# A change to a kernel

A Trainium2 kernel in raw Bass. Each change is traced through the code before it is run; then its result is given, and at the end why.

## The inputs

From the reference program:

~~~python
kernel_name = 'mk_lm_tower_d1_tok_ids1024_r4_8096b7'
~~~

The reference program's inputs, by name, type and shape:

~~~text
x: int32 [32, 128]
L0_tok_emb_W: float32 [256, 64]
L0_tok_emb_b: float32 [256]
L0_tok_Wq: float32 [256, 256]
L0_tok_bq: float32 [256]
L0_tok_Wk: float32 [256, 256]
L0_tok_bk: float32 [256]
L0_tok_Wv: float32 [256, 256]
L0_tok_bv: float32 [256]
L0_tok_Wo: float32 [256, 256]
L0_tok_bo: float32 [256]
L0_attn_Wq: float32 [256, 256]
L0_attn_Wk: float32 [256, 256]
L0_attn_Wv: float32 [256, 256]
L0_attn_Wbeta: float32 [256, 16]
L0_attn_Wg: float32 [256, 256]
L0_attn_Wout: float32 [256, 256]
L0_attn_ln_g: float32 [256]
L0_attn_ln_b: float32 [256]
L0_ffn_gate_w: float32 [32, 256]
L0_ffn_gate_b: float32 [32]
L0_ffn_w1: float32 [32, 257, 1024]
L0_ffn_w2: float32 [32, 1025, 256]
~~~

## The kernel

This version passes the check below. Parts that the changes do not touch are left out, as marked.

~~~python
import concourse.bass as bass
from concourse import mybir
from contextlib import ExitStack
F32 = mybir.dt.float32
I32 = mybir.dt.int32
ALU = mybir.AluOpType
ACT = mybir.ActivationFunctionType
AX = mybir.AxisListType
P = 128
B, T = 32, 128
E, C = 256, 64
H, D = 16, 16
X, HID, TOPK = 32, 1024, 8
KT = E // P
PAIRS = B // 2
HP = H // 2
GB = P // H
# ... lines 18 to 21 left out
EPS = 1e-5
BIG = 1e30
START = 16
class Chain:
    def __init__(self, eng, sem):
        self.eng, self.sem, self.base, self.k, self.i, self.per, self.first = eng, sem, 0, 0, None, 0, 0
    def value(self):
        if self.i is None:
            return self.base + self.k
        return self.i * self.per + (self.base + self.k - self.first * self.per)
    def link(self, ins):
        self.k += 1
        ins.then_inc(self.sem, 1)
        self.eng.wait_ge(self.sem, self.value())
    def enter(self, i, per, first=0):
        self.base, self.k, self.i, self.per, self.first = self.base + self.k, 0, i, per, first
    def leave(self, end):
        assert self.k == self.per, (self.k, self.per)
        self.base, self.k, self.i = self.base + (end - self.first) * self.per, 0, None
def tower(nc, a, out):
    with ExitStack() as life:
        sems = {}
        fresh = []
        def sem(name):
            assert name not in sems, name
            sems[name] = life.enter_context(nc.semaphore(name))
            if "chain" not in name:
                fresh.append(sems[name])
            return sems[name]
        def sb(ctx, name, shape, dt=F32, side=None):
            return ctx.enter_context(nc.sbuf_tensor(name, shape, dt, **({"side": side} if side else {})))
        def pb(ctx, name, width):
            return ctx.enter_context(nc.psum_tensor(name, [P, width], F32))
        def start(sp):
            for s in fresh:
                sp.sem_inc(s, START)
            fresh.clear()
        m = {"start": start}
# ... lines 60 to 66 stand in the diff
        m["h_tab"] = sb(tables, "h_tab", [P, PAIRS, E], side="right")
        m["g_tab"] = sb(tables, "g_tab", [P, PAIRS, E], side="right")
        m["onehot"] = sb(tables, "onehot", [P, PAIRS, T], side="right")
        m["ao"] = sb(tables, "ao", [P, QB, KT, T], side="right")
        m["gq"] = sb(tables, "gq", [P, 2, E], side="right")
        m["sel"] = sb(tables, "sel", [P, 4, 32], side="right")
        for name, shape in (("cnt", [P, PAIRS]), ("stats6", [P, PAIRS, 6]), ("same_half", [P, P])):
            m[name] = sb(tables, name, shape, side="right")
        with ExitStack() as front:
            token_attention(nc, a, m, sem, lambda n, s, d=F32: sb(front, n, s, d))
        held = life.enter_context(ExitStack())
        m["tab"] = sb(held, "tab", [P, PAIRS, 4, E])
        with ExitStack() as front:
            recurrent_inputs(nc, a, m, sem, lambda n, s, d=F32: sb(front, n, s, d))
        with ExitStack() as mid:
            recurrence(nc, a, m, sem, lambda n, s, d=F32: sb(mid, n, s, d), lambda n, w: pb(mid, n, w))
        held.close()
        for name, shape in (("h2", [P, B, E]), ("picked", [P, QUADS, T]), ("merged", [P, KT, X, B]),
                            ("b1_sb", [X, HID]), ("b2_sb", [X, E])):
            m[name] = sb(life, name, shape)
        weights = life.enter_context(ExitStack())
        m["w1_sb"] = [sb(weights, "w1_sb0", [P, QB, KT, HID])]
        m["w2_sb"] = [sb(weights, "w2_sb0", [P, QB, HT, E])]
        with ExitStack() as mid:
# ... lines 91 to 95 left out
        with ExitStack() as last:
            experts(nc, a, m, sem, lambda n, s, d=F32: sb(last, n, s, d))
        weights.close()
        combine(nc, m, sem, out)
def row_statistics(nc, ch, six, mean, var, tmp, eps):
    nc.vector.tensor_tensor(tmp, six[:, :, 1], six[:, :, 4], ALU.subtract)
    nc.vector.tensor_tensor(mean, six[:, :, 1], six[:, :, 4], ALU.add)
    ch.link(nc.vector.tensor_tensor(var, six[:, :, 2], six[:, :, 5], ALU.add))
    nc.vector.scalar_tensor_tensor(tmp, tmp, 0.25, tmp, ALU.mult, ALU.mult)
# ... lines 105 to 117 stand in the diff
    ident, onehot, h_tab = m["ident"], m["onehot"], m["h_tab"]
    emb_w = sb("emb_w", [P, KT, C])
    emb_bc = sb("emb_bc", [P, KT])
    w_nat = sb("w_nat", [P, 4, KT, E])
    w_t = sb("w_t", [P, 4, KT, E])
    bqk = sb("bqk", [P, 2, KT])
    bv_b, bo_b = sb("bv_b", [P, E]), sb("bo_b", [P, E])
    tok = sb("tok", [P, PAIRS, T], I32)
    cid = sb("cid", [P, 1])
    col_head = sb("col_head", [P, GB])
    row_half = sb("row_half", [P, 2])
    ident64 = sb("ident64", [P, C])
    cnt, stats6, same_half = m["cnt"], m["stats6"], m["same_half"]
    cnt1, absent = sb("cnt1", [P, PAIRS]), sb("absent", [P, PAIRS])
    log_diag = sb("log_diag", [P, PAIRS, C])
    logc = sb("logc", [P, PAIRS, C])
    emb_t = sb("emb_t", [P, KT, P])
    q_t = sb("q_t", [P, KT, P])
    k_t = sb("k_t", [P, KT, C])
    k_heads = sb("k_heads", [P, KT, GB, C])
    v_tab = sb("v_tab", [P, E])
    v_pair = sb("v_pair", [P, HP, 2 * D + 2])
    base = sb("base", [P, E])
    score = sb("score", [P, H, C])
    with ExitStack() as ctx:
        ps = [ctx.enter_context(nc.psum_tensor(f"s_ps{i}", [P, 512], F32)) for i in range(8)]
        block = ctx.enter_context(nc.Block())
# ... lines 145 to 151 left out
        def _(sp):
            m["start"](sp)
            for s in range(2):
                src = a["x"].rearrange("(r s) t -> s r t", s=2)[s]
                sp.dma_start(tok[s * C:(s + 1) * C], src.partition_broadcast(C)).then_inc(ld_x, 16)
            for n, w in enumerate(("L0_tok_Wq", "L0_tok_Wk", "L0_tok_Wv", "L0_tok_Wo")):
                sp.dma_start(w_nat[:, n], a[w].rearrange("(k p) i -> p k i", p=P)).then_inc(ld_w, 16)
        @block.scalar
        def _(act):
            act.dma_start(emb_w[:], a["L0_tok_emb_W"].rearrange("(k p) c -> p k c", p=P)).then_inc(ld_e, 16)
            act.dma_start(emb_bc[:], a["L0_tok_emb_b"].rearrange("(k p) -> p k", p=P), allow_slow_non_contiguous=True).then_inc(ld_e, 16)
            act.dma_start(bqk[:, 0], a["L0_tok_bq"].rearrange("(k p) -> p k", p=P), allow_slow_non_contiguous=True).then_inc(ld_e, 16)
            act.dma_start(bqk[:, 1], a["L0_tok_bk"].rearrange("(k p) -> p k", p=P), allow_slow_non_contiguous=True).then_inc(ld_e, 16)
            act.dma_start(bv_b[:], bcast_rows(a["L0_tok_bv"])).then_inc(ld_e, 16)
            act.dma_start(bo_b[:], bcast_rows(a["L0_tok_bo"])).then_inc(ld_e, 16)
            for n in range(4):
                act.wait_ge(w_tp, START + n + 1)
                nc.scalar.copy(w_t[:, n], ps[n][:].rearrange("p (k o) -> p k o", k=KT)).then_inc(w_cp, 1)
            act.wait_ge(c1_ok, START + 1)
            nc.scalar.activation(cnt1[:], cnt1[:], ACT.Ln).then_inc(ln_ok, 1)
            for k in range(KT):
                act.wait_ge(s_mm, START + k + 1)
                nc.scalar.copy(score[:, k * GB:(k + 1) * GB], ps[2 + k][:].rearrange("p (h c) -> p h c", c=C))
            for k in range(2):
                act.wait_ge(c_mm, START + k + 1)
                nc.scalar.copy(logc[:, k * PAIRS // 2:(k + 1) * PAIRS // 2], ps[6 + k][:].rearrange("p (r c) -> p r c", c=C))
        @block.gpsimd
        def _(pool):
            pch = Chain(pool, sem("p_chain0"))
            pch.link(nc.gpsimd.memset(ident[:], 0.0))
            pch.link(nc.gpsimd.affine_select(out=ident[:], in_=ident[:], compare_op=ALU.not_equal, fill=1.0,
                                             base=0, pattern=[[-1, P]], channel_multiplier=1))
# ... lines 184 to 191 left out
            pch.link(nc.gpsimd.affine_select(out=col_head[:], in_=col_head[:], compare_op=ALU.is_ge, fill=0.0,
                                             base=0, pattern=[[-D, GB]], channel_multiplier=1))
            pch.link(nc.gpsimd.affine_select(out=col_head[:], in_=col_head[:], compare_op=ALU.is_ge, fill=0.0,
                                             base=D - 1, pattern=[[D, GB]], channel_multiplier=-1))
# ... lines 196 to 201 left out
            nc.gpsimd.tensor_tensor(ident64[:], ident[:, 0:C], ident[:, C:P], ALU.add).then_inc(masks, 1)
        @block.vector
        def _(dve):
# ... lines 205 to 215 left out
            nc.vector.tensor_scalar(cnt1[:], cnt[:], 1.0, None, ALU.max).then_inc(c1_ok, 1)
# ... lines 217 to 231 left out
            nc.vector.tensor_tensor(log_diag[:], ident64[:].unsqueeze(1).broadcast_to([P, PAIRS, C]),
                                    cnt1[:].unsqueeze(2).broadcast_to([P, PAIRS, C]), ALU.mult).then_inc(c_dg, 1)
# ... lines 234 to 242 left out
        def _(pe):
            pe.wait_ge(masks, START + 1)
            for n in range(4):
                pe.wait_ge(ld_w, START + 16 * 4)
                for ki in range(KT):
                    for ko in range(KT):
                        last = nc.tensor.transpose(ps[n][:, ki * E + ko * P:ki * E + (ko + 1) * P],
                                                   w_nat[:, n, ko, ki * P:(ki + 1) * P], ident[:])
# ... lines 251 to 253 left out
            for ko in range(KT):
                for ki in range(KT):
                    nc.tensor.matmul(ps[4][:, ko * P:(ko + 1) * P], w_t[:, 0, ki, ko * P:(ko + 1) * P], emb_t[:, ki],
                                     start=ki == 0, stop=ki == KT - 1)
            for ko in range(KT):
                for ki in range(KT):
                    last = nc.tensor.matmul(ps[4][:, 2 * P + ko * C:2 * P + (ko + 1) * C],
# ... lines 261 to 263 left out
            for ki in range(KT):
                nc.tensor.matmul(ps[5][:, 0:E], emb_t[:, ki], w_t[:, 2, ki], start=ki == 0, stop=ki == KT - 1)
            for k in range(KT):
                last = nc.tensor.transpose(ps[5][:, E + k * P:E + (k + 1) * P], emb_t[:, k], ident[:])
# ... lines 268 to 270 left out
            for k in range(KT):
                nc.tensor.matmul(ps[2 + k][:], q_t[:, k], k_heads[:, k].rearrange("p h c -> p (h c)"),
                                 start=True, stop=True).then_inc(s_mm, 1)
            pe.wait_ge(c_dg, START + 1)
            for k in range(2):
                nc.tensor.matmul(ps[6 + k][:], same_half[:],
                                 log_diag[:, k * PAIRS // 2:(k + 1) * PAIRS // 2].rearrange("p r c -> p (r c)"),
                                 start=True, stop=True).then_inc(c_mm, 1)
    with ExitStack() as ctx:
        def sbx(n, s):
            return ctx.enter_context(nc.sbuf_tensor(n, s, F32))
        logit = [sbx(f"logit{i}", [P, H, C]) for i in range(2)]
        prob = [sbx(f"prob{i}", [P, H * C]) for i in range(2)]
        prob_t = [sbx(f"prob_t{i}", [P, HP, P]) for i in range(2)]
        top = [sbx(f"top{i}", [P, H]) for i in range(2)]
        rden = [sbx(f"rden{i}", [P, HP, 2]) for i in range(2)]
        cx = [sbx(f"cx{i}", [P, E]) for i in range(2)]
        cx_t = [sbx(f"cx_t{i}", [P, KT, P]) for i in range(2)]
        bn = [sbx(f"bn{i}", [P, 6]) for i in range(2)]
        yrow = [sbx(f"yrow{i}", [P, E]) for i in range(2)]
        ps_t = [ctx.enter_context(nc.psum_tensor(f"ps_t{i}", [P, HP * P], F32)) for i in range(2)]
        ps_c = [ctx.enter_context(nc.psum_tensor(f"ps_c{i}", [P, 512], F32)) for i in range(2)]
        ps_y = [ctx.enter_context(nc.psum_tensor(f"ps_y{i}", [P, 512], F32)) for i in range(2)]
        block = ctx.enter_context(nc.Block())
        def par(name):
            return [sem(f"{name}{i}") for i in range(2)]
        lg_ok, ex_ok, pt_mm, pt_ok, cx_mm, cx_ok, ct_mm, ct_ok, y_mm, y_ok = (
            par(n) for n in ("lg_ok", "ex_ok", "pt_mm", "pt_ok", "cx_mm", "cx_ok", "ct_mm", "ct_ok", "y_mm", "y_ok"))
        sc_ok = par("sc_ok")
        TURNS = PAIRS // 2
        @block.sync
        def _(sp):
            m["start"](sp)
        @block.gpsimd
        def _(pool):
            with nc.gpsimd.Fori(0, TURNS) as i:
                for s in range(2):
                    pool.wait_ge(ex_ok[s], START + i)
                    nc.gpsimd.tensor_tensor(logit[s][:], score[:],
                                            logc[:, bass.ds(2 * i + s, 1)].broadcast_to([P, H, C]), ALU.add)\
                        .then_inc(sc_ok[s], 1)
        @block.vector
        def _(dve):
            ch = Chain(dve, sem("v_chain1"))
            def softmax_input(i, s):
                dve.wait_ge(sc_ok[s], START + i + 1)
                ch.link(nc.vector.reduce_max(top[s][:], logit[s][:], AX.X))
                nc.vector.tensor_tensor(logit[s][:], logit[s][:], top[s][:].unsqueeze(2).broadcast_to([P, H, C]),
                                        ALU.subtract).then_inc(lg_ok[s], 1)
            def finish(i, s):
                dve.wait_ge(cx_mm[s], START + i + 1)
                c = ps_c[s][:, 0:HP * (2 * D + 2)].rearrange("p (g n) -> p g n", g=HP)
                ch.link(nc.vector.reciprocal(rden[s][:], c[:, :, 2 * D:]))
                nc.vector.tensor_tensor(cx[s][:].rearrange("p (g s d) -> p g s d", s=2, d=D),
                                        c[:, :, 0:2 * D].rearrange("p g (s d) -> p g s d", d=D),
                                        rden[s][:].unsqueeze(3).broadcast_to([P, HP, 2, D]),
                                        ALU.mult).then_inc(cx_ok[s], 1)
            def output(i, s, r):
                dve.wait_ge(y_mm[s], START + i + 1)
                ch.link(nc.vector.tensor_tensor(yrow[s][:], ps_y[s][:, E:2 * E], base[:], ALU.add))
                ch.link(nc.vector.bn_stats(bn[s][:], yrow[s][:]))
                nc.vector.tensor_copy(stats6[:, bass.ds(r, 1)], bn[s][:].unsqueeze(1))
                nc.vector.tensor_copy(h_tab[:, bass.ds(r, 1)], yrow[s][:].unsqueeze(1)).then_inc(y_ok[s], 1)
            def step(t, new=True, older=True):
                if new:
                    softmax_input(t, 0)
                if older:
                    for s in range(2):
                        finish(t - 2, s)
                if new:
                    softmax_input(t, 1)
                if older:
                    for s in range(2):
# ... lines 344 to 346 left out
            with nc.vector.Fori(2, TURNS) as t:
                ch.enter(t, 2 * 4, 2)
# ... lines 349 to 353 left out
        def _(act):
# ... lines 355 to 359 left out
            def copy_prob(i, s):
                act.wait_ge(pt_mm[s], START + i + 1)
                act.wait_ge(cx_mm[s], START + i)
                nc.scalar.copy(prob_t[s][:].rearrange("p g c -> p (g c)"), ps_t[s][:]).then_inc(pt_ok[s], 1)
            def copy_context(i, s):
                act.wait_ge(ct_mm[s], START + i + 1)
                act.wait_ge(y_mm[s], START + i)
                nc.scalar.copy(cx_t[s][:].rearrange("p k c -> p (k c)"), ps_y[s][:, 0:E]).then_inc(ct_ok[s], 1)
            def step(t, new=True, old=True, older=True):
                if old:
# ... lines 370 to 386 left out
        def _(pe):
# ... lines 388 to 393 left out
            def context(i, s):
                pe.wait_ge(pt_ok[s], START + i + 1)
                pe.wait_ge(cx_ok[s], START + i)
                n = 2 * D + 2
# ... lines 398 to 401 left out
            def transpose_context(i, s):
                pe.wait_ge(cx_ok[s], START + i + 1)
                pe.wait_ge(y_ok[s], START + i)
                for k in range(KT):
                    last = nc.tensor.transpose(ps_y[s][:, k * P:(k + 1) * P], cx[s][:, k * P:(k + 1) * P], ident[:])
                last.then_inc(ct_mm[s], 1)
            def project(i, s):
                pe.wait_ge(ct_ok[s], START + i + 1)
                for k in range(KT):
                    last = nc.tensor.matmul(ps_y[s][:, E:2 * E], cx_t[s][:, k], w_t[:, 3, k],
                                            start=k == 0, stop=k == KT - 1)
                last.then_inc(y_mm[s], 1)
            def step(t, new=True, old=True):
                for s in range(2):
                    if old:
# ... lines 417 to 419 left out
                if old:
# ... lines 421 to 424 left out
            step(0, old=False)
            with nc.tensor.Fori(1, TURNS) as t:
                step(t)
            step(TURNS, new=False)
UN = 8
UNITS = PAIRS * UN
TV = 2 * PAIRS
HB = E // KT // D
# ... lines 433 to 537 stand in the diff
                                        beta[s][:].unsqueeze(2).broadcast_to([P, H, D]), ALU.mult).then_inc(tb_ok[s], 1)
            def step(t, new=True, old=True):
# ... lines 540 to 553 stand in the diff
        @block.scalar
# ... lines 555 to 596 stand in the diff
                        project(t - 1, s)
                    if new:
                        transpose_rows(t, s)
            step(0, old=False)
# ... lines 601 to 609 stand in the diff
            i, n = i + 1, n - 2 * UN
        while n < 0:
            i, n = i - 1, n + 2 * UN
        self.i, self.n = i, n
        self.u = 2 * UN * i + n
        self.pair, self.s = 2 * i + n // UN, n // UN
        self.v = 4 * i + n // 4
        self.k, self.block = n // 4 % 2, n % 4
        self.first = n % UN == 0
def recurrence(nc, a, m, sem, sb, pb):
    ident, onehot, tab, sel, rec_out = m["ident"], m["onehot"], m["tab"], m["sel"], m["rec_out"]
    xtab = [sb(f"xtab{i}", [P, D, P]) for i in range(2)]
    utab = [sb(f"utab{i}", [P, D, P]) for i in range(2)]
    hot = [sb(f"hot{i}", [P, T]) for i in range(2)]
    q_st = [sb(f"q_st{i}", [P, E]) for i in range(2)]
    q_pos = [sb(f"q_pos{i}", [P, 2, KT, T]) for i in range(2)]
    fac = [sb(f"fac{i}", [P, UT]) for i in range(2)]
    state = [sb(f"state{i}", [P, UT]) for i in range(4)]
    read = [sb(f"read{i}", [P, 2, IB, T]) for i in range(2)]
    osb = [sb(f"osb{i}", [P, 2, T]) for i in range(2)]
    ps_x = pb("ps_xf", UT)
# ... lines 631 to 633 left out
    TURNS = PAIRS // 2
    with ExitStack() as ctx:
        block = ctx.enter_context(nc.Block())
# ... lines 637 to 643 left out
        def _(sp):
            m["start"](sp)
            dst = rec_out.rearrange("(r b) (k m i) t -> r k i m b t", b=2, k=KT, i=IB)
            def store(i, w):
                v = 4 * i + w
                sp.wait_ge(oe_ok, START + v + 1)
                for ii in range(IB):
                    sp.dma_start(dst[bass.ds(2 * i + w // 2, 1), w % 2, ii].rearrange("o m b t -> (o m) b t"),
                                 osb[w % 2][32 * ii:32 * ii + 32]).then_inc(o_st[w % 2], 16)
            load_output_constants(sp, a, m, o_w)
            for w in range(4):
                store(0, w)
            for k in range(KT):
                sp.wait_ge(o_st[k], START + 64 * 2)
            load_quad(sp, m, 0)
            with nc.sync.Fori(1, TURNS) as i:
                for w in range(4):
                    store(i, w)
        @block.gpsimd
        def _(pool):
# ... lines 664 to 672 left out
            def late_updates(i, n):
# ... lines 674 to 677 left out
                nc.gpsimd.tensor_tensor(out, feat, k_feat.rearrange("p (h j) -> p h j", j=D).unsqueeze(1)
                                        .broadcast_to([P, D // 2, HB, D]), ALU.mult).then_inc(t_pool, 1)
# ... lines 680 to 689 left out
        def _(act):
            def statics(i, n):
# ... lines 692 to 696 left out
                nc.scalar.copy(q_st[x.s][:].unsqueeze(1), tab[:, bass.ds(x.pair, 1), 0]).then_inc(st_ok, 1)
# ... lines 698 to 703 left out
            def factors(i, n):
# ... lines 705 to 707 left out
                nc.scalar.activation(fac[n % 2][:].rearrange("p (n t) -> p n t", t=T)[:, :, 1:],
                                     ps_x[:].rearrange("p (n t) -> p n t", t=T)[:, :, 1:],
                                     ACT.Copy, bias=1.0, scale=-1.0).then_inc(a_ok, 1)
# ... lines 711 to 736 left out
        def _(dve):
            ch = Chain(dve, sem("v_chain4"))
            def tables(i, n, piece):
# ... lines 740 to 744 left out
                nc.vector.tensor_tensor(out, feat, ps_k[:, x.k * P:(x.k + 1) * P]
                                        .rearrange("p (h j) -> p h j", j=D).unsqueeze(1)
                                        .broadcast_to([P, D // 2, HB, D]), ALU.mult).then_inc(t_dve, 1)
# ... lines 748 to 767 left out
        def _(pe):
# ... lines 769 to 845 left out
def load_output_constants(eng, a, m, done):
# ... lines 847 to 850 left out
    for j in range(QB):
        eng.dma_start(m["gb"][j * X:(j + 1) * X], a["L0_ffn_gate_b"].unsqueeze(1)).then_inc(done, 16)
def load_quad(eng, m, i):
    eng.dma_start(m["ao"][:].rearrange("p j k t -> p (j k) t"),
                  m["rec_out"][bass.ds(QB * i, QB)].rearrange("b (k p) t -> p (b k) t", p=P)).then_inc(m["o_ld"], 16)
def recurrent_outputs(nc, a, m, sem, sb, replace_tables):
    ident, onehot, h_tab, g_tab, mhalf = m["ident"], m["onehot"], m["h_tab"], m["g_tab"], m["mhalf"]
# ... lines 858 to 863 left out
    bn = sb("bn_q", [P, QB, 6])
# ... lines 865 to 882 left out
    with ExitStack() as ctx:
# ... lines 884 to 897 left out
        pch, ch = Chain(nc.gpsimd, sem("p_chain1")), Chain(nc.vector, sem("v_chain5"))
        def sync_program(sp, tail):
# ... lines 900 to 906 left out
            for k in range(KT):
                sp.wait_ge(o_st[k], START + 64 * PAIRS)
# ... lines 909 to 920 left out
        def scalar_head(act):
            act.wait_ge(o_gwt, START + 1)
            nc.scalar.copy(gw_t[:], ps_z[:, 0, 0:KT * X].rearrange("p (k x) -> p k x", k=KT)).then_inc(o_gwt_ok, 1)
            act.wait_ge(hot_zero, START + 1)
        def scalar_program(act, tail):
# ... lines 926 to 933 left out
            def copy_picks(i):
                act.wait_ge(o_pt, START + i + 1)
                nc.scalar.copy(pm_t[:], ps_g[:, 1, 0:P]).then_inc(o_ptok, 1)
# ... lines 937 to 946 left out
            def copy_h2(i):
                for h in range(2):
                    act.wait_ge(o_h, START + 2 * i + h + 1)
                    nc.scalar.copy(h2[:, bass.ds(QB * i + 2 * h, 2)], ps_h[:, 2 * h:2 * h + 2]).then_inc(o_hc, 1)
# ... lines 951 to 953 left out
            def entries(i):
# ... lines 955 to 959 left out
                nc.scalar.copy(hq[:], h_tab[:, bass.ds(2 * i, 2)]).then_inc(o_hot, 1)
# ... lines 961 to 986 left out
        def gpsimd_program(pool, tail):
            def root(n, i):
                pool.wait_ge(o_bn[n], START + i + 1)
                nc.gpsimd.tensor_tensor(rs[:, n], ve[:, n], mhalf[:, 0:QB], ALU.pow).then_inc(o_pow[n], 1)
            def scale(i):
# ... lines 992 to 995 left out
            def keep_picks(i):
                pool.wait_ge(o_pm, START + i + 1)
                nc.gpsimd.tensor_copy(picked[:, bass.ds(i, 1)], pm[:].unsqueeze(1)).then_inc(o_pmc, 1)
# ... lines 999 to 1017 left out
        def vector_program(dve, tail):
            def statistics(src, n, i):
# ... lines 1020 to 1024 left out
                row_statistics(nc, ch, bn[:], mean[:, n], ve[:, n], tmp[:], EPS).then_inc(o_bn[n], 1)
# ... lines 1026 to 1035 left out
            def gate(i):
                dve.wait_ge(o_gt, START + i + 1)
                dve.wait_ge(o_zs, START + i + 1)
                nc.vector.tensor_tensor(z[:], z[:], ps_g[:], ALU.mult).then_inc(o_z, 1)
# ... lines 1040 to 1047 left out
            def softmax_input(i):
                dve.wait_ge(o_lg, START + i + 1)
                ch.link(nc.vector.tensor_scalar(lg[:], ps_g[:, 0, 0:T], gb[:, 0:1], None, ALU.add))
                nc.vector.tensor_reduce(nmx[:], lg[:], AX.X, ALU.max, negate=True).then_inc(o_nm, 1)
            def pick(i):
# ... lines 1053 to 1061 left out
                nc.vector.scalar_tensor_tensor(pm[:], rep[:], 0.0, pr[:], ALU.is_lt, ALU.mult).then_inc(o_pm, 1)
# ... lines 1063 to 1092 left out
        def tensor_program(pe, tail):
# ... lines 1094 to 1138 left out
            def merge(i):
                pe.wait_ge(o_pm, START + i + 1)
                nc.tensor.transpose(ps_g[:, 1, 0:P], pm[:], ident[:]).then_inc(o_pt, 1)
# ... lines 1142 to 1172 left out
        for tail in (False, True):
            if tail:
                replace_tables()
            with nc.Block() as block:
                @block.sync
                def _(sp):
                    sync_program(sp, tail)
                @block.scalar
                def _(act):
                    scalar_program(act, tail)
                @block.gpsimd
                def _(pool):
                    gpsimd_program(pool, tail)
                @block.vector
                def _(dve):
                    vector_program(dve, tail)
                @block.tensor
                def _(pe):
                    tensor_program(pe, tail)
# ... lines 1192 to 1194 left out
def load_w1(eng, a, x, h, dst, done):
    eng.dma_start(dst[:, :, h],
                  a["L0_ffn_w1"][bass.ds(x, QB), 0:E].rearrange("x (p k) n -> k p x n", k=KT)[h]).then_inc(done[h], 16)
# ... lines 1198 to 1202 left out
def experts(nc, a, m, sem, sb):
    ident, merged, exp_out = m["ident"], m["merged"], m["exp_out"]
# ... lines 1205 to 1210 left out
    with ExitStack() as ctx:
# ... lines 1212 to 1214 left out
        block = ctx.enter_context(nc.Block())
# ... lines 1216 to 1218 left out
        TURNS = X // QB // 2
        @block.scalar
        def _(act):
            def operands(i, s):
                q = 2 * i + s
                act.wait_ge(l2[s], START + 2 * i)
                nc.scalar.copy(mq[s][:], merged[:, :, bass.ds(QB * q, QB)])
                nc.scalar.copy(sel[s][:], ident[0:X, bass.ds(QB * q, QB)].unsqueeze(2)
                               .broadcast_to([X, QB, B])).then_inc(mq_ok, 1)
            def hidden(i, s):
                act.wait_ge(l1[s], START + 2 * i + 2)
                act.wait_ge(ht, START + 4 * i + 2 * s)
                nc.scalar.activation(hg[:], ps_1[s][:], ACT.Gelu).then_inc(gl, 1)
            operands(0, 0)
            operands(0, 1)
            with nc.scalar.Fori(0, TURNS - 1) as i:
                for s in range(2):
                    hidden(i, s)
                    operands(i + 1, s)
            for s in range(2):
                hidden(TURNS - 1, s)
        @block.sync
        def _(sp):
            m["start"](sp)
            def store(q):
                sp.wait_ge(eo_ok, START + q + 1)
                sp.dma_start(exp_out[:, bass.ds(QB * q, QB)].rearrange("b x e -> x b e"),
                             eo[:, bass.ds(q, 1)].rearrange("p i e -> p (i e)")).then_inc(eo_st, 16)
# ... lines 1247 to 1268 left out
        def _(dve):
            with nc.vector.Fori(0, TURNS) as i:
                for s in range(2):
                    dve.wait_ge(l2[1 - s], START + 2 * i + 2 * s)
                    for h in range(2):
                        dve.wait_ge(ht, START + 4 * i + 2 * s + h + 1)
                        half = slice(h * HT // 2, (h + 1) * HT // 2)
                        nc.vector.tensor_copy(h_t[:, half], ps_t[:, half]).then_inc(htok, 1)
                    dve.wait_ge(l2[s], START + 2 * i + 2)
                    nc.vector.tensor_copy(eo[:, bass.ds(2 * i + s, 1)], ps_2[s][:, 0:E].unsqueeze(1)).then_inc(eo_ok, 1)
        @block.tensor
        def _(pe):
# ... lines 1281 to 1330 left out
def combine(nc, m, sem, out):
    h2, picked, exp_out = m["h2"], m["picked"], m["exp_out"]
    with ExitStack() as ctx:
        def sbx(n, s):
            return ctx.enter_context(nc.sbuf_tensor(n, s, F32))
# ... lines 1336 to 1340 left out
        block = ctx.enter_context(nc.Block())
        def par(name):
            return [sem(f"{name}{i}") for i in range(2)]
        f_mm, f_add, f_out = (par(n) for n in ("z_mm", "z_add", "z_out"))
        f_ld = sem("z_ld")
        TURNS = QUADS // 2
        @block.sync
        def _(sp):
            m["start"](sp)
            src = exp_out.rearrange("(q j) x e -> (j x) q e", j=QB)
            for h in range(2):
                quads = slice(h * QUADS // 2, (h + 1) * QUADS // 2)
                sp.dma_start(oq[:, quads], src[:, quads]).then_inc(f_ld, 16)
                sp.wait_ge(f_ld, START + 16 * (h + 1))
        @block.tensor
        def _(pe):
            for q in range(QUADS):
                i, s = divmod(q, 2)
                if q % (QUADS // 2) == 0:
                    pe.wait_ge(f_ld, START + (32 if q else 16))
                pe.wait_ge(f_add[s], START + i)
                for j in range(QB):
                    rows = slice(j * X, (j + 1) * X)
                    last = nc.tensor.matmul(psx[s][j][:, 0:E], picked[rows, q], oq[rows, q], start=True, stop=True)
                last.then_inc(f_mm[s], 1)
        @block.vector
        def _(dve):
            with nc.vector.Fori(0, TURNS) as i:
                for s in range(2):
                    dve.wait_ge(f_mm[s], START + i + 1)
                    dve.wait_ge(f_out[s], START + 16 * i)
                    for j in range(QB):
                        last = nc.vector.tensor_tensor(res[s][:, bass.ds(j, 1)], psx[s][j][:, 0:E].unsqueeze(1),
                                                       h2[:, bass.ds(2 * QB * i + QB * s + j, 1)], ALU.add)
                    last.then_inc(f_add[s], 1)
        @block.scalar
        def _(act):
            dst = out.rearrange("(q j) t e -> q t j e", j=QB)
            with nc.scalar.Fori(0, TURNS) as i:
                for s in range(2):
                    act.wait_ge(f_add[s], START + i + 1)
                    act.dma_start(dst[bass.ds(2 * i + s, 1)].rearrange("q t j e -> (q t) j e"), res[s][:])\
                        .then_inc(f_out[s], 16)
            for s in range(2):
                act.wait_ge(f_out[s], START + 16 * TURNS)
# ... lines 1386 to 1404 left out
~~~

## The check

Each version is built for the chip and then run in the instruction-level simulator with its race detector on. The run must end, and the outputs must be finite and agree with the reference within bounds. A version can fail by a data race, a semaphore race, a deadlock, NaN or inf, wrong values, a read of memory that it has not written, or a refusal by the build. The simulator fills memory that was never written with NaN and refuses most reads of bytes that still belong to an earlier tile.

## Change 1, to the kernel above

~~~diff
--- before.py
+++ after.py
@@ -60,7 +60,7 @@
         m["rec_out"] = nc.dram_tensor("rec_out", [B, E, T], F32, kind="Internal").ap()
         m["exp_out"] = nc.dram_tensor("exp_out", [B, X, E], F32, kind="Internal").ap()
         m["ident"] = sb(life, "ident", [P, P])
-        m["mhalf"] = sb(life, "mhalf", [P, PAIRS])
+        m["mhalf"] = sb(life, "mhalf", [P, 2 * PAIRS])
         for name, shape in (("w_out", [P, KT, E]), ("lng", [P, E]), ("lnb", [P, E]), ("gw", [X, E]), ("gb", [P, 1])):
             m[name] = sb(life, name, shape)
         tables = life.enter_context(ExitStack())
@@ -105,13 +105,6 @@
     nc.vector.tensor_scalar(mean, mean, 0.5, None, ALU.mult)
     ch.link(nc.vector.tensor_scalar(var, var, 1.0 / E, eps, ALU.mult, ALU.add))
     return nc.vector.tensor_tensor(var, var, tmp, ALU.add)
-def inverse_root(nc, ch, x, y, t):
-    ch.link(nc.vector.tensor_scalar(t.bitcast(I32), x.bitcast(I32), 1, None, ALU.logical_shift_right))
-    ch.link(nc.vector.tensor_scalar(y.bitcast(I32), t.bitcast(I32), -1.0, float(0x5F3759DF), ALU.mult, ALU.add))
-    for _ in range(3):
-        ch.link(nc.vector.scalar_tensor_tensor(t, y, -0.5, y, ALU.mult, ALU.mult))
-        ch.link(nc.vector.tensor_tensor(t, t, x, ALU.mult))
-        ch.link(nc.vector.scalar_tensor_tensor(y, t, 1.5, y, ALU.add, ALU.mult))
 def bcast_rows(vec, parts=P):
     return vec.partition_broadcast(parts)
 def token_attention(nc, a, m, sem, sb):
@@ -433,105 +426,99 @@
 IB = 4
 UT = 2 * IB * T
 def recurrent_inputs(nc, a, m, sem, sb):
-    ident, h_tab, g_tab = m["ident"], m["h_tab"], m["g_tab"]
+    ident, h_tab, g_tab, mhalf = m["ident"], m["h_tab"], m["g_tab"], m["mhalf"]
     cnt, stats6, same_half, tab = m["cnt"], m["stats6"], m["same_half"], m["tab"]
     w_all = sb("w_all", [P, KT, NPROJ])
     wn = sb("wn", [P, PAIRS])
     wm = sb("wm", [P, 2, PAIRS])
     dm = sb("dm", [P, PAIRS])
+    ex2 = sb("ex2", [P, PAIRS])
     mean_row, var_row = sb("mean_row", [P, PAIRS]), sb("var_row", [P, PAIRS])
-    ex2 = sb("ex2", [P, PAIRS])
     mean_b = sb("mean_b", [P, PAIRS])
-    varb = sb("varb", [P, PAIRS])
-    rstd_b = sb("rstd_b", [P, PAIRS])
-    mean_1 = sb("mean_1", [P, PAIRS])
-    var1 = sb("var1", [P, PAIRS])
-    rstd_1 = sb("rstd_1", [P, PAIRS])
+    varb = sb("varb", [P, 2, PAIRS])
+    rstd = sb("rstd", [P, 2, PAIRS])
+    shift_b = sb("shift_b", [P, PAIRS])
     with ExitStack() as ctx:
-        ps = ctx.enter_context(nc.psum_tensor("st_ps", [P, 2, 512], F32))
+        def sbx(n, s):
+            return ctx.enter_context(nc.sbuf_tensor(n, s, F32))
+        x1 = [sbx(f"x1_{i}", [P, E]) for i in range(2)]
+        x1_t = [sbx(f"x1_t{i}", [P, KT, P]) for i in range(2)]
+        sq = [sbx(f"sq{i}", [P, 2 * H, D]) for i in range(2)]
+        norm2 = [sbx(f"norm2_{i}", [P, 2 * H]) for i in range(2)]
+        rnorm = [sbx(f"rnorm{i}", [P, 2 * H]) for i in range(2)]
+        beta = [sbx(f"beta{i}", [P, H]) for i in range(2)]
+        sig = [sbx(f"sig{i}", [P, E]) for i in range(2)]
+        ps = [ctx.enter_context(nc.psum_tensor(f"st_ps{i}", [P, 512], F32)) for i in range(2)]
+        ps_x = [ctx.enter_context(nc.psum_tensor(f"ps_x{i}", [P, 512], F32)) for i in range(2)]
+        ps_qk = [ctx.enter_context(nc.psum_tensor(f"ps_qk{i}", [P, 2 * E], F32)) for i in range(2)]
+        ps_vg = [ctx.enter_context(nc.psum_tensor(f"ps_vg{i}", [P, 2 * E], F32)) for i in range(2)]
         block = ctx.enter_context(nc.Block())
-        ld_a, w_ok, sum_mm = (sem(n) for n in ("ld_a", "w_ok", "sum_mm"))
+        def par(name):
+            return [sem(f"{name}{i}") for i in range(2)]
+        ld_a, w_ok, sum_mm, var_ok, std_ok, sh_ok = (
+            sem(n) for n in ("ld_a", "w_ok", "sum_mm", "var_ok", "std_ok", "sh_ok"))
+        x_ok, xt_mm, xt_ok, qk_mm, vg_mm, sq_ok, bt_ok, sg_ok, nm_ok, rn_ok, vg_free, tb_ok = (
+            par(n) for n in ("x_ok", "xt_mm", "xt_ok", "qk_mm", "vg_mm", "sq_ok", "bt_ok", "sg_ok", "nm_ok", "rn_ok",
+                             "vg_free", "tb_ok"))
+        TURNS = PAIRS // 2
         @block.sync
         def _(sp):
             m["start"](sp)
             for n, w in enumerate(("L0_attn_Wq", "L0_attn_Wk", "L0_attn_Wv", "L0_attn_Wg")):
                 sp.dma_start(w_all[:, :, n * E:(n + 1) * E], a[w].rearrange("(k p) o -> p k o", p=P)).then_inc(ld_a, 16)
             sp.dma_start(w_all[:, :, 4 * E:], a["L0_attn_Wbeta"].rearrange("(k p) o -> p k o", p=P)).then_inc(ld_a, 16)
-            sp.wait_ge(ld_a, START + 16 * 5)
+        @block.gpsimd
+        def _(pool):
+            pool.wait_ge(var_ok, START + 1)
+            nc.gpsimd.tensor_tensor(rstd[:], varb[:], mhalf[:].rearrange("p (n r) -> p n r", n=2), ALU.pow)\
+                .then_inc(std_ok, 1)
+            def roots(i, s):
+                pool.wait_ge(nm_ok[s], START + i + 1)
+                pool.wait_ge(tb_ok[s], START + i)
+                nc.gpsimd.tensor_tensor(rnorm[s][:], norm2[s][:], mhalf[:], ALU.pow).then_inc(rn_ok[s], 1)
+            with nc.gpsimd.Fori(0, TURNS) as i:
+                for s in range(2):
+                    roots(i, s)
         @block.vector
         def _(dve):
-            ch = Chain(dve, sem("v_chain2"))
+            ch = Chain(dve, sem("v_chain3"))
             mean_r, var_r = mean_row[:], var_row[:]
+            nc.vector.tensor_scalar(wn[:], cnt[:], 1.0 / T, None, ALU.mult)
             ch.link(row_statistics(nc, ch, stats6[:], mean_r, var_r, dm[:], 0.0))
-            ch.link(nc.vector.tensor_scalar(wn[:], cnt[:], 1.0 / T, None, ALU.mult))
             nc.vector.tensor_tensor(wm[:, 0], wn[:], mean_r, ALU.mult).then_inc(w_ok, 1)
             dve.wait_ge(sum_mm, START + 1)
-            ch.link(nc.vector.tensor_copy(mean_b[:], ps[:, 0, 0:PAIRS]))
-            ch.link(nc.vector.tensor_tensor(dm[:], mean_r, mean_b[:], ALU.subtract))
+            ch.link(nc.vector.tensor_tensor(dm[:], mean_r, ps[0][:, 0:PAIRS], ALU.subtract))
             ch.link(nc.vector.tensor_tensor(ex2[:], dm[:], dm[:], ALU.mult))
             ch.link(nc.vector.tensor_tensor(ex2[:], ex2[:], var_r, ALU.add))
             nc.vector.tensor_tensor(wm[:, 1], wn[:], ex2[:], ALU.mult).then_inc(w_ok, 1)
+            nc.vector.tensor_copy(mean_b[:], ps[0][:, 0:PAIRS])
             dve.wait_ge(sum_mm, START + 2)
-            ch.link(nc.vector.tensor_scalar(varb[:], ps[:, 1, 0:PAIRS], EPS, None, ALU.add))
-            inverse_root(nc, ch, varb[:], rstd_b[:], ex2[:])
-            ch.link(nc.vector.tensor_tensor(mean_1[:], dm[:], rstd_b[:], ALU.mult))
-            ch.link(nc.vector.tensor_tensor(var1[:], var_r, rstd_b[:], ALU.mult))
-            ch.link(nc.vector.tensor_tensor(var1[:], var1[:], rstd_b[:], ALU.mult))
-            ch.link(nc.vector.tensor_scalar(var1[:], var1[:], EPS, None, ALU.add))
-            inverse_root(nc, ch, var1[:], rstd_1[:], ex2[:])
-        @block.tensor
-        def _(pe):
-            for n in range(2):
-                pe.wait_ge(w_ok, START + n + 1)
-                nc.tensor.matmul(ps[:, n, 0:PAIRS], same_half[:], wm[:, n], start=True, stop=True).then_inc(sum_mm, 1)
-    with ExitStack() as ctx:
-        def sbx(n, s):
-            return ctx.enter_context(nc.sbuf_tensor(n, s, F32))
-        x1 = [sbx(f"x1_{i}", [P, E]) for i in range(2)]
-        x1_t = [sbx(f"x1_t{i}", [P, KT, P]) for i in range(2)]
-        raw = [sbx(f"raw{i}", [P, 2 * E]) for i in range(2)]
-        sq = [sbx(f"sq{i}", [P, 2 * H, D]) for i in range(2)]
-        norm2 = [sbx(f"norm2_{i}", [P, 2 * H]) for i in range(2)]
-        newton = [sbx(f"newton{i}", [P, 2 * H]) for i in range(2)]
-        rnorm = [sbx(f"rnorm{i}", [P, 2 * H]) for i in range(2)]
-        beta = [sbx(f"beta{i}", [P, H]) for i in range(2)]
-        sig = [sbx(f"sig{i}", [P, E]) for i in range(2)]
-        ps_x = [ctx.enter_context(nc.psum_tensor(f"ps_x{i}", [P, 512], F32)) for i in range(2)]
-        ps_qk = ctx.enter_context(nc.psum_tensor("ps_qk", [P, 2 * E], F32))
-        ps_vg = ctx.enter_context(nc.psum_tensor("ps_vg", [P, 2 * E], F32))
-        block = ctx.enter_context(nc.Block())
-        def par(name):
-            return [sem(f"{name}{i}") for i in range(2)]
-        x_ok, xt_mm, xt_ok, pj_mm, sq_ok, sg_ok, tb_ok = (
-            par(n) for n in ("x_ok", "xt_mm", "xt_ok", "pj_mm", "sq_ok", "sg_ok", "tb_ok"))
-        vg_free = par("vg_free")
-        TURNS = PAIRS // 2
-        @block.vector
-        def _(dve):
-            ch = Chain(dve, sem("v_chain3"))
+            ch.link(nc.vector.tensor_scalar(varb[:, 0], ps[1][:, 0:PAIRS], EPS, None, ALU.add))
+            nc.vector.scalar_tensor_tensor(varb[:, 1], varb[:, 0], EPS, var_r, ALU.mult, ALU.add).then_inc(var_ok, 1)
+            dve.wait_ge(std_ok, START + 1)
+            nc.vector.scalar_tensor_tensor(shift_b[:], mean_b[:], -1.0, rstd[:, 0], ALU.mult, ALU.mult)\
+                .then_inc(sh_ok, 1)
             def rows(i, s, r):
-                h = h_tab[:, bass.ds(r, 1)]
-                ch.link(nc.vector.tensor_scalar(h, h, mean_b[:, bass.ds(r, 1)], rstd_b[:, bass.ds(r, 1)],
-                                                ALU.subtract, ALU.mult))
                 dve.wait_ge(xt_mm[s], START + i)
-                nc.vector.tensor_scalar(x1[s][:].unsqueeze(1), h, mean_1[:, bass.ds(r, 1)], rstd_1[:, bass.ds(r, 1)],
-                                        ALU.subtract, ALU.mult).then_inc(x_ok[s], 1)
+                nc.vector.tensor_scalar(x1[s][:].unsqueeze(1), h_tab[:, bass.ds(r, 1)], mean_row[:, bass.ds(r, 1)],
+                                        rstd[:, 1, bass.ds(r, 1)], ALU.subtract, ALU.mult).then_inc(x_ok[s], 1)
+            def norms(i, s):
+                dve.wait_ge(sq_ok[s], START + i + 1)
+                dve.wait_ge(rn_ok[s], START + i)
+                ch.link(nc.vector.reduce_sum(norm2[s][:], sq[s][:], AX.X))
+                nc.vector.tensor_scalar(norm2[s][:], norm2[s][:], 1e-24, None, ALU.max).then_inc(nm_ok[s], 1)
             def values(i, s, r):
                 dve.wait_ge(sg_ok[s], START + i + 1)
                 nc.vector.tensor_tensor(tab[:, bass.ds(r, 1), 3].rearrange("p o (h d) -> p (o h) d", d=D),
-                                        ps_vg[:, 0:E].rearrange("p (h d) -> p h d", d=D),
+                                        ps_vg[s][:, 0:E].rearrange("p (h d) -> p h d", d=D),
                                         beta[s][:].unsqueeze(2).broadcast_to([P, H, D]), ALU.mult)
-                nc.vector.tensor_tensor(g_tab[:, bass.ds(r, 1)], ps_vg[:, E:].unsqueeze(1), sig[s][:].unsqueeze(1), ALU.mult)\
-                    .then_inc(vg_free[s], 1)
-            def norms(i, s):
-                dve.wait_ge(sq_ok[s], START + i + 1)
-                ch.link(nc.vector.reduce_sum(norm2[s][:], sq[s][:], AX.X))
-                ch.link(nc.vector.tensor_scalar(norm2[s][:], norm2[s][:], 1e-24, None, ALU.max))
-                inverse_root(nc, ch, norm2[s][:], rnorm[s][:], newton[s][:])
+                nc.vector.tensor_tensor(g_tab[:, bass.ds(r, 1)], ps_vg[s][:, E:].unsqueeze(1), sig[s][:].unsqueeze(1),
+                                        ALU.mult).then_inc(vg_free[s], 1)
             def table(i, s, r):
+                dve.wait_ge(rn_ok[s], START + i + 1)
                 ch.link(nc.vector.tensor_tensor(
                     tab[:, bass.ds(r, 1), 0:2].rearrange("p o j (h d) -> p (o j h) d", d=D),
-                    raw[s][:].rearrange("p (h d) -> p h d", d=D),
+                    ps_qk[s][:].rearrange("p (h d) -> p h d", d=D),
                     rnorm[s][:].unsqueeze(2).broadcast_to([P, 2 * H, D]), ALU.mult))
                 nc.vector.tensor_tensor(tab[:, bass.ds(r, 1), 2].rearrange("p o (h d) -> p (o h) d", d=D),
                                         tab[:, bass.ds(r, 1), 1].rearrange("p o (h d) -> p (o h) d", d=D),
@@ -540,14 +527,13 @@
                 for s in range(2):
                     if new:
                         rows(t, s, 2 * t + s)
-                for s in range(2):
                     if old:
+                        norms(t - 1, s)
                         values(t - 1, s, 2 * (t - 1) + s)
-                        norms(t - 1, s)
                         table(t - 1, s, 2 * (t - 1) + s)
             step(0, old=False)
             with nc.vector.Fori(1, TURNS) as t:
-                ch.enter(t, 2 * (1 + 13 + 1), 1)
+                ch.enter(t, 2 * 2, 1)
                 step(t)
             ch.leave(TURNS)
             step(TURNS, new=False)
@@ -555,42 +541,58 @@
         def _(act):
             def copy_rows(i, s):
                 act.wait_ge(xt_mm[s], START + i + 1)
-                act.wait_ge(pj_mm[s], START + i)
+                act.wait_ge(qk_mm[s], START + i)
+                act.wait_ge(vg_mm[s], START + i)
                 nc.scalar.copy(x1_t[s][:].rearrange("p k c -> p (k c)"), ps_x[s][:, 0:E]).then_inc(xt_ok[s], 1)
-            def squares(i, s):
-                act.wait_ge(pj_mm[s], START + i + 1)
+            def activations(i, s):
+                act.wait_ge(qk_mm[s], START + i + 1)
                 act.wait_ge(tb_ok[s], START + i)
-                nc.scalar.activation(beta[s][:], ps_x[s][:, E:E + H], ACT.Sigmoid)
-                nc.scalar.activation(sig[s][:], ps_vg[:, E:], ACT.Sigmoid).then_inc(sg_ok[s], 1)
-                nc.scalar.copy(raw[s][:], ps_qk[:])
-                nc.scalar.square(sq[s][:], ps_qk[:].rearrange("p (h d) -> p h d", d=D)).then_inc(sq_ok[s], 1)
+                nc.scalar.square(sq[s][:], ps_qk[s][:].rearrange("p (h d) -> p h d", d=D)).then_inc(sq_ok[s], 1)
+                act.wait_ge(vg_mm[s], START + i + 1)
+                nc.scalar.activation(beta[s][:], ps[s][:, 0:H], ACT.Sigmoid).then_inc(bt_ok[s], 1)
+                nc.scalar.activation(sig[s][:], ps_vg[s][:, E:], ACT.Sigmoid).then_inc(sg_ok[s], 1)
+            def hidden_rows(i, s, r):
+                h = h_tab[:, bass.ds(r, 1)].rearrange("p o e -> p (o e)")
+                nc.scalar.activation(h, h, ACT.Identity, bias=shift_b[:, bass.ds(r, 1)], scale=rstd[:, 0, bass.ds(r, 1)])
             def step(t, new=True, old=True):
                 for s in range(2):
                     if old:
-                        squares(t - 1, s)
+                        activations(t - 1, s)
                     if new:
                         copy_rows(t, s)
+                    if old:
+                        hidden_rows(t - 1, s, 2 * (t - 1) + s)
+            act.wait_ge(sh_ok, START + 1)
             step(0, old=False)
             with nc.scalar.Fori(1, TURNS) as t:
                 step(t)
             step(TURNS, new=False)
         @block.tensor
         def _(pe):
+            for n in range(2):
+                pe.wait_ge(w_ok, START + n + 1)
+                nc.tensor.matmul(ps[n][:, 0:PAIRS], same_half[:], wm[:, n], start=True, stop=True).then_inc(sum_mm, 1)
+            pe.wait_ge(ld_a, START + 16 * 5)
             def transpose_rows(i, s):
                 pe.wait_ge(x_ok[s], START + i + 1)
-                pe.wait_ge(sg_ok[s], START + i)
+                pe.wait_ge(xt_ok[s], START + i)
                 for k in range(KT):
                     last = nc.tensor.transpose(ps_x[s][:, k * P:(k + 1) * P], x1[s][:, k * P:(k + 1) * P], ident[:])
                 last.then_inc(xt_mm[s], 1)
             def project(i, s):
                 pe.wait_ge(xt_ok[s], START + i + 1)
-                pe.wait_ge(sq_ok[1 - s], START + i + s)
-                pe.wait_ge(vg_free[1 - s], START + i + s)
-                for dst, lo, n in ((ps_qk[:], 0, 2 * E), (ps_vg[:], 2 * E, 2 * E), (ps_x[s][:, E:E + H], 4 * E, H)):
+                pe.wait_ge(tb_ok[s], START + i)
+                for k in range(KT):
+                    last = nc.tensor.matmul(ps_qk[s][:], x1_t[s][:, k], w_all[:, k, 0:2 * E],
+                                            start=k == 0, stop=k == KT - 1)
+                last.then_inc(qk_mm[s], 1)
+                pe.wait_ge(bt_ok[s], START + i)
+                pe.wait_ge(vg_free[s], START + i)
+                for dst, lo, n in ((ps[s][:, 0:H], 4 * E, H), (ps_vg[s][:], 2 * E, 2 * E)):
                     for k in range(KT):
                         last = nc.tensor.matmul(dst, x1_t[s][:, k], w_all[:, k, lo:lo + n],
                                                 start=k == 0, stop=k == KT - 1)
-                last.then_inc(pj_mm[s], 1)
+                last.then_inc(vg_mm[s], 1)
             def step(t, new=True, old=True):
                 for s in range(2):
                     if old:
@@ -601,9 +603,6 @@
             with nc.tensor.Fori(1, TURNS) as t:
                 step(t)
             step(TURNS, new=False)
-        @block.sync
-        def _(sp):
-            m["start"](sp)
 class Unit:
     def __init__(self, i, n):
         while n >= 2 * UN:
~~~

### Trace

1. The hunks in order.
   - Setup: `mhalf` grows from [P, 16] to [P, 32].
   - `inverse_root` is removed.
   - `recurrent_inputs`, allocation: `varb` and `rstd` become [P, 2, 16]; `shift_b` is new; `raw`, `newton`, `mean_1` and `var1` go. PSUM is now `st_ps0/1`, `ps_x0/1`, `ps_qk0/1`, `ps_vg0/1`.
   - Two blocks become one. New semaphores are `var_ok`, `std_ok`, `sh_ok` and the pairs `qk_mm`, `vg_mm`, `bt_ok`, `nm_ok`, `rn_ok`. `v_chain2` and `pj_mm` go.
   - GpSimd gets a program (two forms of `pow`). Vector's statistics, `rows`, `norms`, `values` and `table` change; chain `per` goes from 30 to 4.
   - Scalar: `squares` becomes `activations`, and `hidden_rows` is new. Tensor: the sum matmuls come first, and `project` is split. The second sync program is dropped.

2. Space. Each PSUM tensor holds 512 fp32 = 2 KiB, one bank, so 4 × 2 = 8 banks: exactly full, and the previous `ExitStack` has closed. SBUF loses two `raw` buffers of 2 KiB each and gains about 64 B in `mhalf` plus small rows. It shrinks in `recurrent_inputs`; in the other phases it grows by the 64 B of `mhalf`.

3. Start values. Does one `m["start"]` cover every new semaphore? All `sem` and `par` calls but that of `v_chain3` stand above `@block.sync`, and `v_chain3` contains "chain", so it counts from 0. The removed second start has nothing left to raise.

4. The sync program's removed `sp.wait_ge(ld_a, START + 16 * 5)` now stands in the Tensor program before any `project`. Five DMAs of 16 give 80, so only the full count meets it. `w_all` has no other reader.

5. Statistics on Vector. `wn` is written without a link, and then `row_statistics` has three links inside or around it before `wm[:, 0]` reads `wn`; later linked instructions on this FIFO engine stand between. `w_ok` 17 lets Tensor write `ps[0]`, and `sum_mm` 17 lets Vector read it. `dm` and both `ex2` writes are linked before their readers.
   `mean_b` is copied from `ps[0]` after the second `w_ok`. The concurrent matmul writes `ps[1]`, another bank. `varb[:, 0]` is linked before `varb[:, 1]` reads it. That link also follows the `mean_b` copy, so `shift_b` reads finished data.

6. Arithmetic. Old: h' = (h − mean_b)·rb and x1 = (h' − (mean_r − mean_b)·rb)·r1, with r1 = (var_r·rb² + EPS)^−½. Then x1 = (h − mean_r)·rb·r1, and rb·r1 = (var_r + EPS·varb)^−½. The new `varb[:, 1]` is `varb[:, 0]`·EPS + var_r, the same. The hidden row is h·rb + (−mean_b·rb), which `shift_b` and `scale=rstd[:, 0, ...]` give. Now `rows` must read the raw h.

7. Could `hidden_rows` overwrite h before `rows` has read it? At t = 1 Scalar rewrites row 0 after `copy_rows(1, 0)`, and it had already waited for `xt_mm[0]` 17 in `copy_rows(0, 0)`. That increment follows `x_ok[0]` 17, raised by `rows(0, 0)` itself. At t = 8 rows 14 and 15 have the same order from step 7. Vector meanwhile reads row 2t + s, another row. Each row is rewritten once.
   `bias` and `scale` are [P, 1] pointers, which an ACTIVATE takes. Pool writes `rstd`, raises `std_ok`, Vector waits and raises `sh_ok`, Scalar waits: ordered through Vector.

8. `mhalf`. `roots` needs 32 columns, and 2·H = 32 matches; the first pow views it as [P, 2, 16], matching `rstd`. Who writes −0.5, and over the full width before this block? No printed line does; the mask lines of the Pool program in `token_attention`, among others, are left out. This stays open. The old width of 16 for a printed reader of only `QB` columns hints at an earlier, whole-tensor fill, but proves nothing.

9. PSUM hand-overs.
   - `ps[s]`: `project(0, s)` writes beta there. It waits for `xt_ok[s]`, after `x_ok[s]`, after Vector's reads of both `ps` banks. Later trips wait `bt_ok[s]` at START + i, raised by the sigmoid that reads it.
   - `ps_x[s]`: the transpose waits `xt_ok[s]` START + i, so copy i − 1 is done.
   - `ps_qk[s]`: do Scalar's square and Vector's `table` collide? `table` waits `rn_ok[s]` i + 1, after `nm_ok`, after `sq_ok`, which the square raises. Tensor rewrites after `tb_ok[s]` i.
   - `ps_vg[s]`: Vector reads after `sg_ok`, raised by the sigmoid on that bank; Tensor returns after `vg_free`.
   - Each matmul pair over k finishes its group before the next opens, and beta and vg sit in different banks.

10. SBUF reuse.
   - `x1[s]` is rewritten after `xt_mm[s]` i.
   - `x1_t[s]` needs both readers done: `act.wait_ge(qk_mm[s], START + i)` and the same for `vg_mm`.
   - `sq`, `beta` and `sig` are rewritten after `tb_ok[s]` i, on the last instruction of `table`, behind `norms` and `values`.
   - `norm2[s]` waits `rn_ok[s]` i, so Pool has read it. `rnorm[s]` waits `tb_ok[s]` i; its read is linked before that increment.
   - Within `norms`, the linked reduce precedes the max; within `table`, the linked q/k write precedes the beta product.

11. Chain count. Per step and s, `norms` links once and `table` once: 4, equal to `2 * 2`. Step 0 links none. `leave(8)` adds 7·4, and the tail goes on from there.

12. Progress. Trip t = 1: Tensor `project(0, 0)` needs `xt_ok[0]` 17, from Scalar's step 0. Vector runs `rows(1, 0)` with `xt_mm[0]` 17 before blocking in `norms(0, 0)`, so `transpose_rows(1, 0)` gets `x_ok[0]` 18. Scalar's square needs only `qk_mm[0]` 17; Pool then needs `nm_ok[0]` 17, and `table(0, 0)` ends with `tb_ok[0]` 17.
   Trip 4: `project(3, 0)` wants `tb_ok`, `bt_ok` and `vg_free` at 19, all from step 3. Trip 8: `norms(7, s)` wants `rn_ok` 23, and Pool's last roots want `nm_ok` 24, raised there. Every wait points to earlier work; no cycle.

13. Legality. Pool touches only SBUF (`varb`, `rstd`, `norm2`, `rnorm`, `mhalf`), and its `pow` form already stands in `root`. Vector operations have at most one PSUM input. Ten more semaphores are held; the total and clashes with names in unprinted programs cannot be formed here. Among printed names none collides.

14. Weighing. The riskiest new access is Scalar's in-place rewrite of `h_tab`, closed by `act.wait_ge(xt_mm[s], START + i + 1)` one step earlier. What stays open is the unprinted fill of `mhalf`, which would show as an unwritten read, and the semaphore names. No printed line yields a fault, so the forecast is that the version passes.

Verdict before the run: it passes the check (chance of passing: 86 in 100).

### Result

The version passed the check.

## Why change 1 passed

A near version deadlocked:

~~~text
DeadlockException: Deadlock detected!
simulate(): machine quiescent with 5 timeline(s) still parked — deadlock:
  Core 0: ACT waits for PE, PE waits for DVE, DVE waits for ACT.
  The program has branches, so an instruction said to be still to come may never run.
  Core 0: ACT is stuck at I-940 (RegisterAlu, just before kernel.py:545): xt_mm0 (Sem151) is 17 and must be >= 18. PE I-1037 (Matmult, kernel.py:578) would add 1, but comes 2 instructions after I-1034, where PE is stuck.
[cut]
~~~

From that version to this one (the hunks that bear on the fault; 9 others are left out):

~~~diff
--- before.py
+++ after.py
@@ -524,9 +526,8 @@
             def step(t, new=True, old=True):
                 for s in range(2):
-                    if old:
-                        norms(t - 1, s)
                     if new:
                         rows(t, s, 2 * t + s)
                     if old:
+                        norms(t - 1, s)
                         values(t - 1, s, 2 * (t - 1) + s)
                         table(t - 1, s, 2 * (t - 1) + s)
@@ -556,8 +557,9 @@
             def step(t, new=True, old=True):
                 for s in range(2):
+                    if old:
+                        activations(t - 1, s)
                     if new:
                         copy_rows(t, s)
                     if old:
-                        activations(t - 1, s)
                         hidden_rows(t - 1, s, 2 * (t - 1) + s)
             act.wait_ge(sh_ok, START + 1)
@@ -594,8 +596,8 @@
             def step(t, new=True, old=True):
                 for s in range(2):
+                    if old:
+                        project(t - 1, s)
                     if new:
                         transpose_rows(t, s)
-                    if old:
-                        project(t - 1, s)
             step(0, old=False)
             with nc.tensor.Fori(1, TURNS) as t:
~~~

The easiest place to break is the order inside each `step`, since three engines wait on one another across turns. Here Vector runs `rows(t, s, 2 * t + s)` before `norms(t - 1, s)`, Scalar runs `activations(t - 1, s)` before `copy_rows(t, s)`, and Tensor runs `project(t - 1, s)` before `transpose_rows(t, s)`.

The near version had all three the other way round. At t = 1 Scalar sat in `copy_rows(1, 0)`, needing `xt_mm[0]` at 18. The message prints exactly that: 17, "must be >= 18". Tensor's matching transpose needed `x_ok[0]` at 18. Vector raises it in `rows(1, 0)`, which stood behind `norms(0, 0)` waiting for `sq_ok[0]` at 17. That increment is in `activations(0, 0)`, behind Scalar's blocked copy. This is the printed cycle of ACT, PE and DVE.

In the passing order `rows(1, 0)` needs only `xt_mm[0]` at 17, already raised in step 0, so `x_ok[0]` reaches 18 without Scalar. By the code, Vector's order alone would cut this cycle, while swapping Scalar alone would leave Tensor ahead of `project(0, 0)`; neither variant was run. The rule is in-order issue behind a blocking wait; it follows from the code and the message.

On a chip. No chip run of this version is shown, and a pass in the simulator leaves that open.

The trace in hindsight. The forecast was right. Step 12 decided it: it noted that `rows(1, 0)` goes ahead with `xt_mm[0]` at 17 "before blocking in `norms(0, 0)`", the link that the near version lacked. Its values 18, 19, 23 and 24, step 11's 4 links and step 13's ten semaphores recount correctly. 

Steps 8 and 13 rested on left-out lines. The pass settles both in the simulator: `mhalf` is filled before use, and the semaphore names and total build. Step 14 named the `h_tab` rewrite as riskiest, while the near run shows the engine order was the touchier point. The trace did not discuss that `values` reads `beta` after waiting only on `sg_ok`; the sigmoid writing `beta` precedes the one raising `sg_ok` on the same in-order Scalar queue.

To carry over. When a software-pipelined loop mixes new-turn and old-turn work on several engines, write down each engine's order in the first mixed turn and check that the wait at each head is met by something not queued behind another engine's blocked wait.
